# A change to a kernel

A Trainium2 kernel in raw Bass. Each change is traced through the code before it is run; then its result is given, and at the end why.

## The inputs

From the reference program:

~~~python
kernel_name = 'mk_metaformer_d4_conv_nchw128_r2_08458f'
~~~

The reference program's inputs, by name, type and shape:

~~~text
x: float32 [4, 64, 128, 128]
L0_conv_qkv_w: float32 [192, 64]
L0_conv_proj_w: float32 [64, 64]
L0_conv_proj_b: float32 [64]
L0_conv_bias_table: float32 [225, 4]
L0_ffn_gate_w: float32 [32, 64]
L0_ffn_gate_b: float32 [32]
L0_ffn_weight1: float32 [32, 65, 256]
L0_ffn_weight2: float32 [32, 257, 64]
L1_conv_gamma: float32 [64]
L1_conv_beta: float32 [64]
L1_conv_w_lbp: float32 [64, 64, 3, 3]
L1_conv_w_1x1: float32 [64, 64, 1, 1]
L1_conv_b_1x1: float32 [64]
L1_ffn_router_w: float32 [64, 8]
L1_ffn_router_b: float32 [8]
L1_ffn_expert_w: float32 [8, 64, 64]
L1_ffn_expert_b: float32 [8, 64]
L2_conv_kernel_td: float32 [64, 1, 9, 64]
L2_conv_kernel_dt: float32 [64, 1, 9, 64]
L2_conv_kernel_lr: float32 [64, 1, 9, 64]
L2_conv_kernel_rl: float32 [64, 1, 9, 64]
L2_ffn_gate_w: float32 [32, 64]
L2_ffn_gate_b: float32 [32]
L2_ffn_weight1: float32 [32, 65, 256]
L2_ffn_weight2: float32 [32, 257, 64]
L3_conv_w_d: float32 [4, 64, 1, 1, 1]
L3_conv_w_u: float32 [4, 64, 1, 3, 3]
L3_conv_w_r: float32 [4, 64, 1, 3, 3]
L3_conv_w_l: float32 [4, 64, 1, 3, 3]
L3_conv_bn_d: float32 [4, 4, 64]
L3_conv_bn_u: float32 [4, 4, 64]
L3_conv_bn_r: float32 [4, 4, 64]
L3_conv_bn_l: float32 [4, 4, 64]
L3_ffn_router_w: float32 [64, 8]
L3_ffn_router_b: float32 [8]
L3_ffn_expert_w: float32 [8, 64, 64]
L3_ffn_expert_b: float32 [8, 64]
~~~

## The kernel

This version passes the check below. Parts that the changes do not touch are left out, as marked.

~~~python
import numpy as np
import concourse.bass as bass
from concourse import mybir
from contextlib import ExitStack
FP32 = mybir.dt.float32
ALU = mybir.AluOpType
ACT = mybir.ActivationFunctionType
AX = mybir.AxisListType
B, C, H, W = 4, 64, 128, 128
S = H * W
class Link:
    def __init__(self, eng, sem):
        self.eng, self.sem, self.base, self.n = eng, sem, 0, 0
# ... lines 14 to 17 left out
    def mark(self, ins):
        ins.then_inc(self.sem, 1)
        self.n += 1
        return self.n
    def until(self, n):
        self.eng.wait_ge(self.sem, self.base + n)
    def enter(self, i, per_iteration):
        self.start, self.per = self.base + self.n, per_iteration
        self.base, self.n = self.start + i * per_iteration, 0
    def leave(self, iterations):
        assert self.n == self.per, (self.n, self.per)
        self.base, self.n = self.start + iterations * self.per, 0
class Arena:
# ... lines 31 to 36 left out
    def sb(self, name, shape, dt=FP32):
        return self.ctx.enter_context(self.nc.sbuf_tensor(f"{self.stage}_{name}", shape, dt))
    def ps(self, name, shape, dt=FP32):
        return self.ctx.enter_context(self.nc.psum_tensor(f"{self.stage}_{name}", shape, dt))
    def sem(self, name):
        self.sems.append(self.nc.alloc_semaphore(name=f"{self.stage}_{name}"))
        return self.sems[-1]
def eye(pool, link, m):
    link(pool.memset(m, 0.0))
    link(pool.affine_select(out=m, in_=m, compare_op=ALU.not_equal, fill=1.0, base=0,
                            pattern=[[-1, 128]], channel_multiplier=1))
# ... lines 48 to 69 left out
def stage_window_attention(nc, x, qkv_w, proj_w, proj_b, bias_table, tok):
    WS, NH, SHIFT = 8, 4, 4
    STEP = 4
    NSTEP = W // WS // STEP
    T = STEP * WS * WS
    STRIPS = H // WS
    NX = 4
# ... lines 77 to 96 left out
        bias = a.sb("bias", [128, 2, 2, NH, 64])
        cut = a.sb("cut", [128, 3, 64])
        xs = a.sb("xs", [128, NX, 8, 128])
# ... lines 100 to 102 left out
        qs = a.sb("qs", [128, STEP, 2, 64])
        ks = a.sb("ks", [128, NH, T])
        vs = a.sb("vs", [128, NSTEP, STEP, 128])
# ... lines 106 to 126 left out
        x_in = [a.sem(f"x_in{i}") for i in range(NX)]
# ... lines 128 to 156 left out
        stored = [a.sem(f"stored{i}") for i in range(2)]
# ... lines 158 to 564 left out
def stage_choice_ffn(nc, stage, tok, gate_w, gate_b, weight1, weight2):
    E, K, HID = 32, 8, 256
    TS = 8
    TILE = 128 * TS
    NT = S // TILE
    EPS = 1e-5
    POOL_SCALES = (1, 3)
    with ExitStack() as ctx:
# ... lines 573 to 585 left out
        xs = a.sb("xs", [128, B, TS, C])
# ... lines 587 to 592 left out
        at = a.sb("at", [128, K], U32)
# ... lines 594 to 600 left out
        rows = a.sb("rows", [128, K, C])
# ... lines 602 to 611 left out
        same = a.sb("same", [128, 2, K, 128])
# ... lines 613 to 620 left out
        pC = a.ps("pC", [128, 512])
# ... lines 622 to 631 left out
        x_in = [a.sem(f"x_in{i}") for i in range(B)]
# ... lines 633 to 669 left out
        def _(sp):
# ... lines 671 to 686 left out
        def _(pool):
# ... lines 688 to 723 left out
        def _(dve):
# ... lines 725 to 740 left out
            def scale(t, b, n):
# ... lines 742 to 794 left out
        def _(act):
# ... lines 796 to 809 left out
            def save_logits(t, b, n):
# ... lines 811 to 814 left out
                for m in range(2):
                    act.activation(out[:, m, :, :], pG[m][:, :].rearrange("q (j p) -> q j p", p=128), ACT.Identity,
                                   bias=gb[:, 0:1]).then_inc(logits_saved, 1)
# ... lines 818 to 836 left out
        def _(pe):
# ... lines 838 to 887 left out
            for j in range(K):
# ... lines 889 to 892 left out
                for k in range(j, K):
                    m = same_before[:, j % 2, :] if k == j else same[:, j % 2, k, :]
                    ins = pe.matmul(pB[:, k:k + 1], m, ones[:, 0:1], start=(j == 0 and k == 0), stop=(k == j),
                                    skip_group_check=True)
                ins.then_inc(summed, 1)
def stage_conv_bn(nc, tok, gamma, beta, w_lbp, w_1x1, b_1x1):
    TS = 8
    TILE = 128 * TS
    R, P2 = TILE // W, W // 2
    NT = S // TILE
    EPS_LN, EPS_BN = 1e-6, 1e-5
    POOL_SCALES = (1, 3)
    with ExitStack() as ctx:
# ... lines 906 to 910 left out
        bias = a.sb("bias", [128, 1, 2, C])
# ... lines 912 to 920 left out
        xs = a.sb("xs", [128, B, TS, C])
# ... lines 922 to 931 left out
        pC = [a.ps(f"pC{i}", [128, 512]) for i in range(2)]
# ... lines 933 to 941 left out
        x_in = [a.sem(f"x_in{i}") for i in range(B)]
# ... lines 943 to 960 left out
        conv_ready = a.sem("conv_ready")
        y_ready = a.sem("y_ready")
        mixed = a.sem("mixed")
        sum_ready = a.sem("sum_ready")
        stored = [a.sem(f"stored{i}") for i in range(2)]
# ... lines 966 to 968 left out
        def over_strips(eng, body, link=None, per=0):
# ... lines 970 to 986 left out
        def _(sp):
# ... lines 988 to 990 left out
            for p in range(2):
                part = slice(64 * p, 64 * p + 64)
# ... lines 993 to 1021 left out
        def _(pool):
# ... lines 1023 to 1037 left out
            for k in (0, 64, -64):
                link(pool.affine_select(out=halves[:, :], in_=halves[:, :], compare_op=ALU.not_equal, fill=0.5,
                                        base=k, pattern=[[-1, 128]], channel_multiplier=1))
# ... lines 1041 to 1062 left out
        def _(dve):
# ... lines 1064 to 1075 left out
            for m, pi, po, tap in parity_blocks(3, 1):
                rows, cols = slice(64 * pi, 64 * pi + 64), slice(64 * po, 64 * po + 64)
# ... lines 1078 to 1088 left out
            def scale(t, b, n):
# ... lines 1090 to 1114 left out
            def add_relu(b, i, n, par):
                dve.wait_ge(conv_ready, n + 3)
                dve.wait_ge(mixed, n + 1)
                dve.scalar_tensor_tensor(y[:, par, :, :].rearrange("p r w -> p (r w)"), pC[par][:, :], 0.0,
                                         u_flat(b, i), ALU.max, ALU.add).then_inc(y_ready, 1)
            def u_flat(b, i):
                return u[:, :, :, :].rearrange("p b r w -> p (b r w)")[:, bass.ds((b * H + i * R) * P2, R * P2)]
            def add_rest(n, par):
                dve.wait_ge(mixed, n + 3)
                dve.wait_ge(r_biased, n + 1)
                dve.wait_ge(stored[par], 8 * (n - par) + 16)
                dve.tensor_tensor(h[:, par, :, :].rearrange("p t c -> p (t c)"),
                                  xs[:, par, :, :].rearrange("p t c -> p (t c)"), pY[par][:, :], ALU.add).then_inc(sum_ready, 1)
# ... lines 1128 to 1132 left out
        def _(act):
# ... lines 1134 to 1138 left out
            def root(t, b, n):
                s = st[:, b, 1, :]
                act.wait_ge(var_ready, n + 3)
                act.activation(s, s, ACT.Sqrt, bias=eps[:, 0:1], scale=1.0 / C).then_inc(std_ready, 1)
            def save(t, b, n):
                act.wait_ge(h_turned, n + 5)
                dst = u[:, b, bass.ds(t * R, R), :].rearrange("q r (a j) -> q j r a", j=TS // 2)
# ... lines 1146 to 1149 left out
            act.activation(mv[:, 4:5], pC[1][:, 0:1], ACT.Sqrt, bias=eps[:, 1:2]).then_inc(bn_std, 1)
            act.wait_ge(bn_ready, 1)
            def normalise(b, i, n, par, top, bottom):
                act.wait_ge(conv_ready, n + 1)
                r0, r1 = int(top), R + 2 - int(bottom)
                kw = dict(bias=mv[:, 5:6], scale=mv[:, 4:5])
# ... lines 1156 to 1159 left out
                src = u[:, b, bass.ds(i * R + r0 - 1, r1 - r0), :]
                act.activation(xn[:, par, r0:r1, :], src, ACT.Identity, **kw)
                for p in range(2):
                    rows = slice(64 * p, 64 * p + 64)
# ... lines 1164 to 1170 left out
        def _(pe):
# ... lines 1172 to 1177 left out
            pe.transpose(pC[0][:, 0:128], w1_rows[:, :], ident[:, :]).then_inc(w_turned, 1)
# ... lines 1179 to 1181 left out
            pe.sem_inc(y_ready, 1)
            pe.sem_inc(mixed, 2)
            pe.sem_inc(conv_ready, 1)
# ... lines 1185 to 1192 left out
            for k in range(2):
                pe.wait_ge(mean_in, k + 1)
                pe.matmul(pC[k][:, 0:1], halves[:, :], mv[:, k:k + 1], start=True, stop=True).then_inc(mean_out, 1)
            def convolve(n, par):
                pe.wait_ge(xn_ready, n + 1)
                pe.wait_ge(y_ready, n + 1)
                for k in range(3):
                    for beside, src in enumerate((xn, xb)):
                        ins = pe.matmul(pC[par][:, :], wc[:, k, beside, :], src[:, par, k:k + R, :],
                                        start=(k == 0 and not beside), stop=(k == 2 and beside == 1))
                ins.then_inc(conv_ready, 1)
            def mix(n, par):
                pe.wait_ge(y_ready, n + 3)
# ... lines 1206 to 1212 left out
            with pe.Fori(0, B * NT // 2 - 1) as t:
# ... lines 1214 to 1226 left out
def since(eng, sem, value):
    if not isinstance(value, int) or value > 0:
        eng.wait_ge(sem, value)
def stage_top2_ffn(nc, stage, tok, router_w, router_b, expert_w, expert_b, gate_rows, rows=None, image=None):
    E = 8
    TS = 8
    J = 2 * TS
    TILE = 128 * TS
    NB = B * S // (2 * TILE)
    EPS = 1e-5
    BIG = 1e30
    XR = 6
    HR = 3
    with ExitStack() as ctx:
# ... lines 1241 to 1247 left out
        xs = a.sb("xs", [128, XR, 2, TS, C] if rows is None else [128, TS, C])
# ... lines 1249 to 1257 left out
        one = a.sb("one", [128, 2, J, E])
# ... lines 1259 to 1267 left out
        y = a.sb("y", [128, 2, 2, TS, C]) if rows is None else None
# ... lines 1269 to 1278 left out
        x_in = [a.sem(f"x_in{i}") for i in range(XR if rows is None else 1)]
# ... lines 1280 to 1302 left out
        y_ready = a.sem("y_ready")
        stored = [a.sem(f"stored{i}") for i in range(2)]
        block = ctx.enter_context(nc.Block())
        def over_beats(eng, body, link=None, per=0):
# ... lines 1307 to 1309 left out
            with eng.Fori(0, loops) as t:
# ... lines 1311 to 1316 left out
            for n in range(2 + 6 * loops, NB):
                body(Beat(n, n % 6, n // 6))
        def tokens(m):
# ... lines 1320 to 1326 stand in the diff
            return rows.rearrange("p c b w -> p (b w) c")[:, bass.ds(m.n * J + TS * i, TS), :]
        def y_of(m, i):
            v = y[:, m.k % 2, i, :, :] if rows is None else x_of(m, i)
            return v.rearrange("p (s q) c -> p q s c", s=2)
        @block.sync
        def _(sp):
# ... lines 1333 to 1335 left out
            sp.dma_start(rl, router_w[C - 1:C, :].rearrange("a e -> (a e)").partition_broadcast(128)).then_inc(w_in, 16)
            for q in range(4):
                two = expert_w[2 * q:2 * q + 2, :, :]
                sp.dma_start(ew[:, q, :], two.rearrange("a d c -> d a c")).then_inc(w_in, 16)
                sp.dma_start(el[:, q, :],
                             two[:, C - 1, :].partition_broadcast(C)).then_inc(w_in, 16)
            def load(m):
                since(sp, out_ready, 2 * (m - XR) + 2)
                sp.dma_start(xs[:, m % XR, :, :, :].rearrange("p a j c -> p a (j c)"),
# ... lines 1345 to 1351 stand in the diff
                             gs[:, m % 2, :]).then_inc(g_out[m % 2], 16)
            def spread_gates(m, i):
                sp.wait_ge(g_out[m % 2], 16 * (m // 2 + 1))
                for q in range(4):
                    since(sp, mixed, 8 * (m - 1) + 4 * i + q + 1)
                    src = gate_rows[m, 2 * q:2 * q + 2, 1024 * i:1024 * i + 1024]
                    sp.dma_start(z[:, i, q, :], src.partition_broadcast(C)).then_inc(g_in[i][q], 16)
            def store(m):
                if rows is None:
                    sp.wait_ge(y_ready, 2 * m + 2)
                    sp.dma_start(tokens(m), y[:, m % 2, :, :, :].rearrange("p a j c -> p a (j c)")).then_inc(stored[m % 2], 16)
                elif (m + 1) * J % W == 0:
# ... lines 1364 to 1371 stand in the diff
            sp.wait_ge(w_cut, 1)
            sp.dma_start(rw[126:127, 0:E], router_b.rearrange("(a e) -> a e", a=1)).then_inc(b_in, 16)
            sp.dma_start(ew[126:128, :, :], expert_b.rearrange("(q a) c -> a q c", a=2)).then_inc(b_in, 16)
            if rows is not None:
# ... lines 1376 to 1380 left out
            for n in range(NB):
                if rows is None and XR <= n + 4 < NB:
                    load(n + 4)
                if rows is not None and 2 * n + 7 < 2 * NB:
# ... lines 1385 to 1390 left out
                if rows is not None and 2 * n + 8 < 2 * NB:
# ... lines 1392 to 1394 left out
            store(NB - 1)
            if rows is None:
# ... lines 1397 to 1403 stand in the diff
            pool.memset(eps[:, :], EPS)
            pool.memset(rw[:, :], 0.0)
            pool.memset(h[:, :, :, :, :], 1.0)
            eye(pool, link, ident[:, :])
            pool.iota(order_i[:, :], pattern=[[-1, E]], base=E, channel_multiplier=0).then_inc(const_ready, 1)
            if rows is not None:
                def join(m):
                    for i in range(2):
                        pool.wait_ge(x_in[0], 32 * m.n + 16 * i + 16)
                        pool.tensor_tensor(x_of(m, i), x_of(m, i), xs[:, :, :], ALU.add).then_inc(joined, 1)
                over_beats(pool, join)
        @block.vector
        def _(dve):
# ... lines 1417 to 1424 left out
            def stats(m):
                if rows is None:
                    dve.wait_ge(x_in[m.k], m.q * 16 + 16)
# ... lines 1428 to 1498 left out
        def _(act):
            act.wait_ge(const_ready, 1)
            def root(m):
                act.wait_ge(var_ready, m.n + 1)
                act.activation(mom[:, 2, :], mom[:, 2, :], ACT.Sqrt, bias=eps[:, 0:1], scale=1.0 / C).then_inc(std_ready, 1)
            def normalise(m, i):
# ... lines 1505 to 1507 left out
                for j in range(TS):
                    at = slice(TS * i + j, TS * i + j + 1)
                    ins = act.activation(h[:, i, j, 0:C - 1, :], bcast(x[:, j, 0:C - 1], C - 1, 2), ACT.Identity,
                                         bias=nm[:, m.k % 2, at], scale=sd[:, m.k % 2, at])
# ... lines 1512 to 1532 left out
            def finish(m, i):
# ... lines 1534 to 1537 left out
                act.activation(y_of(m, i), pY[i][:, :].rearrange("p (q s c) -> p q s c", q=4, s=2),
                               ACT.Copy).then_inc(y_ready, 1)
# ... lines 1540 to 1579 left out
        def _(pe):
# ... lines 1581 to 1655 left out
def stage_sweeps(nc, tok, kernels):
    TS = 8
    TILE = 128 * TS
    R, P2 = TILE // W, W // 2
    NT = S // TILE
    KW = 9
    PAD = 2
    EPS = 1e-6
    STEPS = H - 1
    BL = 8
    NB = W // BL
    POOL_SCALES = (1, 3)
    with ExitStack() as ctx:
# ... lines 1669 to 1675 left out
        xs = a.sb("xs", [128, B, TS, C])
# ... lines 1677 to 1680 left out
        row = [[a.sb(f"row{p}{c}", [128, 2, P2 + 2 * PAD]) for c in range(2)] for p in range(2)]
# ... lines 1682 to 1685 left out
        pC = [a.ps(f"pC{i}", [128, 512]) for i in range(2)]
# ... lines 1687 to 1694 left out
        x_in = [a.sem(f"x_in{i}") for i in range(B)]
# ... lines 1696 to 1706 left out
        conv_ready = [a.sem(f"conv_ready{c}") for c in range(2)]
# ... lines 1708 to 1715 left out
        stored = [a.sem(f"stored{i}") for i in range(2)]
# ... lines 1717 to 1725 left out
        def over_steps(eng, sweep, body):
            g0 = sweep * STEPS
            par0 = FIRST[sweep]
            def at(t, k):
# ... lines 1730 to 1755 left out
        def _(sp):
# ... lines 1757 to 1766 left out
            def load(w0, buf):
                for c in range(2):
                    for m in range(2):
                        sp.dma_start(xw[:, buf, c, m, :, :], block_rows(c, w0)[:, m, :, :]).then_inc(w_loaded[buf], 16)
            def store(i, w0, buf):
                for c in range(2):
                    sp.wait_ge(added[c], BL * (i + 1) + 1)
                    for m in range(2):
                        sp.dma_start(block_rows(c, w0)[:, m, :, :], xw[:, buf, c, m, :, :]).then_inc(stored[buf], 16)
            load(W - BL, 0)
            load(W - 2 * BL, 1)
            with sp.Fori(0, NB // 2 - 1) as t:
                for buf in range(2):
                    w0 = t * (-2 * BL) + (W - BL * (1 + buf))
                    w2 = t * (-2 * BL) + (W - BL * (3 + buf))
                    store(2 * t + buf, w0, buf)
                    sp.wait_ge(stored[buf], 64 * (t + 1))
# ... lines 1784 to 1786 left out
            for buf in range(2):
                sp.wait_ge(stored[buf], 64 * NB // 2)
        @block.gpsimd
        def _(pool):
# ... lines 1791 to 1807 left out
            def center(t, b, n):
                pool.wait_ge(mean_ready, n + 1)
                pool.wait_ge(h_turned, n + 1)
                pool.tensor_tensor(h[:, b, :, :], xs[:, b, :, :], bcast(st[:, b, 0, :], TS), ALU.subtract).then_inc(centered, 1)
# ... lines 1812 to 1818 left out
        def _(dve):
            link = Link(dve, dve_done)
            dve.wait_ge(const_ready, 1)
            for s in range(4):
# ... lines 1823 to 1830 left out
                for m, pi, po, tap in parity_blocks(KW, KW // 2):
                    rows, cols = slice(64 * pi, 64 * pi + 64), slice(64 * po, 64 * po + 64)
# ... lines 1833 to 1835 left out
            def total(t, b, n):
                dve.wait_ge(x_in[b], 16 * (t + 1))
                dve.tensor_reduce(st[:, b, 0, :], xs[:, b, :, :], AX.X, ALU.add).then_inc(total_ready, 1)
# ... lines 1839 to 1844 left out
            def scale(t, b, n):
# ... lines 1846 to 1852 left out
            def make(sweep, c, i, g, par, r=None):
                dve.wait_ge(conv_ready[c], g)
# ... lines 1855 to 1862 left out
            for sweep in range(3):
                if sweep != 1:
                    for c in range(2):
# ... lines 1866 to 1868 left out
                        dve.tensor_copy(row[0][c][:, :, PAD:PAD + P2], line(sweep, c, 0 if sweep == 0 else (0, 0))).then_inc(row_ready[c], 1)
                over_steps(dve, sweep, lambda i, g, par: [make(sweep, c, i, g, par) for c in range(2)])
                if sweep == 1:
                    for c in range(2):
                        dve.wait_ge(saved[c], 2 * STEPS + 2)
                    def move(n, k):
                        dve.wait_ge(taken, n + 1)
                        lo = exchange(n, 0, 1)
                        dve.tensor_copy(exchange(n, 1, 0), lo).then_inc(moved, 1)
# ... lines 1878 to 1880 left out
            def add(c, r, s, buf):
                dve.wait_ge(turned[c], r + 1)
                dve.tensor_tensor(xw[:, buf, c, :, BL - 1 - s, :], xw[:, buf, c, :, BL - 1 - s, :],
                                  pT[c][:, 0:128].rearrange("q (m c) -> q m c", m=2), ALU.add).then_inc(added[c], 1)
            def last(i, buf, first):
# ... lines 1886 to 1894 left out
            over_blocks(dve, last)
        @block.scalar
        def _(act):
# ... lines 1898 to 1902 left out
            def root(t, b, n):
                s = st[:, b, 1, :]
                act.wait_ge(var_ready, n + 3)
                act.activation(s, s, ACT.Sqrt, bias=eps[:, 0:1], scale=1.0 / C).then_inc(std_ready, 1)
            def save(t, b, n):
                act.wait_ge(h_turned, n + 5)
                dst = y[:, b, bass.ds(t * R, R), :].rearrange("q r (a j) -> q j r a", j=TS // 2)
                act.activation(dst, pH[b % 2][:, :].rearrange("q (j r a) -> q j r a", j=TS // 2, r=R),
                               ACT.Copy).then_inc(u_saved, 1)
            pipelined(act, NT, [(root, 1), (square, 2), (save, -1)])
            def save_row(sweep, c, i, g, par, firsts):
                act.wait_ge(row_ready[c], g + firsts)
                act.activation(line(sweep, c, i), row[par][c][:, :, PAD:PAD + P2], ACT.Copy).then_inc(saved[c], 1)
            for sweep in range(3):
                firsts = 2 if sweep == 2 else 1
                over_steps(act, sweep, lambda i, g, par: [save_row(sweep, c, i, g, par, firsts) for c in range(2)])
                if sweep == 1:
# ... lines 1920 to 1928 left out
                    with act.Fori(0, CHUNKS // 2 - 1) as t:
# ... lines 1930 to 1935 left out
            def pack(i, buf, first):
                for s in range(BL):
                    r, par = BL * i + s, (FIRST[3] + s) % 2
                    for c in range(2):
# ... lines 1940 to 1942 left out
                        act.activation(packed[par][c][:, :, :], row[par][c][:, :, PAD:PAD + P2],
# ... lines 1944 to 1946 left out
        def _(pe):
# ... lines 1948 to 1969 left out
            def conv(sweep, c, g, par, firsts):
                pe.wait_ge(row_ready[c], g - 1 + firsts)
                for m in range(5):
                    ins = pe.matmul(pC[c][:, 0:2 * P2], wc[:, sweep, m, :], row[1 - par][c][:, :, m:m + P2],
                                    start=(m == 0), stop=(m == 4))
                ins.then_inc(conv_ready[c], 1)
            for sweep in range(3):
                firsts = 2 if sweep == 2 else 1
                over_steps(pe, sweep, lambda i, g, par: [conv(sweep, c, g, par, firsts) for c in range(2)])
# ... lines 1979 to 1983 left out
            def last(i, buf, first):
                for s in range(BL + 1):
                    if s < BL and not (first and s == 0):
                        for c in range(2):
                            conv(3, c, 3 * STEPS + BL * i + s, (FIRST[3] + s) % 2, 2)
                    if s > 0:
# ... lines 1990 to 2033 stand in the diff
        x_in = [a.sem(f"x_in{i}") for i in range(B)]
        total_ready = a.sem("total_ready")
        mean_ready = a.sem("mean_ready")
        inverted = a.sem("inverted")
        centered = a.sem("centered")
        squared = a.sem("squared")
# ... lines 2040 to 2084 stand in the diff
            for s in relu_ready:
# ... lines 2086 to 2106 stand in the diff
            pool.sem_inc(var_ready, 2)
            def center(t, b, n):
                pool.wait_ge(mean_ready, n + 1)
                pool.wait_ge(y_ready, n + 1)
# ... lines 2111 to 2131 stand in the diff
            dve.wait_ge(bn_std, 1)
            link(dve.reciprocal(var, var))
            link(dve.tensor_tensor(gam, gam, var, ALU.mult))
            link(dve.tensor_tensor(mean, mean, gam, ALU.mult))
# ... lines 2136 to 2142 stand in the diff
            def mean(t, b, n):
                dve.wait_ge(total_ready, n + 1)
                dve.tensor_scalar(st[:, b, 0, :], st[:, b, 0, :], 1.0 / C, None, ALU.mult).then_inc(mean_ready, 1)
# ... lines 2146 to 2148 left out
            def scale(t, b, n):
                s = st[:, b, 1, :]
                dve.wait_ge(std_ready, n + 1)
                dve.reciprocal(s, s).then_inc(inverted, 1)
                dve.wait_ge(inverted, n + 1)
# ... lines 2154 to 2201 stand in the diff
                act.wait_ge(centered, n + 5)
                act.wait_ge(var_ready, n + 1)
                act.activation(sq[:, b % 2, :, :], h[:, b, :, :], ACT.Square).then_inc(squared, 1)
            def root(t, b, n):
                s = st[:, b, 1, :]
                act.wait_ge(var_ready, n + 3)
# ... lines 2208 to 2246 stand in the diff
    gate_rows = nc.dram_tensor("gate_rows", (32, 8, 2048), FP32, kind="Internal").ap()
    stage_window_attention(nc, p["x"], p["L0_conv_qkv_w"], p["L0_conv_proj_w"], p["L0_conv_proj_b"],
                           p["L0_conv_bias_table"], tok)
    stage_choice_ffn(nc, "c0", tok, *(p["L0_ffn_" + n] for n in ("gate_w", "gate_b", "weight1", "weight2")))
    stage_conv_bn(nc, tok, *(p["L1_conv_" + n] for n in ("gamma", "beta", "w_lbp", "w_1x1", "b_1x1")))
# ... lines 2252 to 2260 stand in the diff
    import numpy as _np
    import concourse.bacc as _bacc
    from concourse import mybir as _mybir
# ... lines 2264 to 2266 left out
    for name, value in inputs.items():
        a = _np.ascontiguousarray(value)
        arrays[f"in_{name}"] = a
        params[name] = nc.dram_tensor(f"in_{name}", a.shape, _mybir.dt.from_np(a.dtype), kind="ExternalInput").ap()
    out = nc.dram_tensor("out", (B, C, H, W), _mybir.dt.float32, kind="ExternalOutput").ap()
# ... lines 2272 to 2274 left out
~~~

## The check

Each version is built for the chip and then run in the instruction-level simulator with its race detector on. The run must end, and the outputs must be finite and agree with the reference within bounds. A version can fail by a data race, a semaphore race, a deadlock, NaN or inf, wrong values, a read of memory that it has not written, or a refusal by the build. The simulator fills memory that was never written with NaN and refuses most reads of bytes that still belong to an earlier tile. The race detector takes semaphore waits and drains, with what follows from them, as order. Queue order serves between TensorE's matmuls and transposes, except in the row-tile case below; on another engine it does not order a compute instruction's write after an earlier compute instruction's read, whatever the distance. It also counts as data races, when nothing orders them, two engines on one PSUM bank and 32-partition quadrant, reads included; two matmuls from different row tiles of one tiling mode into one bank and quadrant; and two Pool instructions in which different Q7 cores both read or both write the same 16 partitions, the cores being counted from each operand's start partition. A wait on an engine's compute instruction covers its earlier compute instructions. Most reads of SBUF or PSUM bytes last written under another tensor's name are refused, padding included.

## Change 1, to the kernel above

~~~diff
--- before.py
+++ after.py
@@ -1320,7 +1320,8 @@
             return tok[m * 2 * TILE:(m + 1) * 2 * TILE, :].rearrange("(a p j) c -> p a (j c)", a=2, j=TS)
         def tokens_of_columns(t):
             b, w0 = t * TS // W, t * TS % W
-            return tok[b * S:(b + 1) * S, :].rearrange("(h w) c -> h w c", h=H)[:, w0:w0 + TS, :]
+            v = tok[b * S:(b + 1) * S, :].rearrange("(r s w) c -> s r w c", s=2, w=W)
+            return v[:, :, w0:w0 + TS, :].rearrange("s r t c -> s r (t c)")
         def x_of(m, i):
             if rows is None:
                 return xs[:, m.k, i, :, :]
@@ -1345,7 +1346,7 @@
                              tokens(m)).then_inc(x_in[m % XR], 16)
             def load_columns(t):
                 since(sp, joined, t)
-                sp.dma_start(xs[:, :, :], tokens_of_columns(t)).then_inc(x_in[0], 16)
+                sp.dma_start(xs[:, :, :].rearrange("p t c -> p (t c)"), tokens_of_columns(t)).then_inc(x_in[0], 16)
             def keep_gates(m):
                 sp.wait_ge(gs_saved, m + 1)
                 sp.dma_start(gate_rows[m, :, :].rearrange("e (j p) -> (e j) p", p=128),
@@ -1364,8 +1365,10 @@
                     b = m * J // W
                     sp.wait_ge(y_ready, 2 * m + 2)
                     for cs in (slice(16 * i, 16 * i + 16) for i in range(4)):
-                        dst = image[b:b + 1, cs, :, :].rearrange("a c h w -> h (a c) w")
-                        sp.dma_start(dst, rows[:, cs, b:b + 1, :].rearrange("p c a w -> p c (a w)")).then_inc(stored[0], 16)
+                        dst = image[b:b + 1, cs, :, :].rearrange("a c (r s) w -> s r (a c) w", s=2)
+                        for s in range(2):
+                            src = rows[H // 2 * s:H // 2 * (s + 1), cs, b:b + 1, :].rearrange("p c a w -> p c (a w)")
+                            sp.dma_start(dst[s], src).then_inc(stored[0], 16)
             if rows is None:
                 for m in range(XR):
                     load(m)
@@ -1397,7 +1400,7 @@
                 for i in range(2):
                     sp.wait_ge(stored[i], 16 * (NB // 2))
             else:
-                sp.wait_ge(stored[0], 16 * 4 * B)
+                sp.wait_ge(stored[0], 16 * 8 * B)
         @block.gpsimd
         def _(pool):
             link = Link(pool, pool_done)
@@ -1990,44 +1993,48 @@
                         for c in range(2):
                             turn_out(c, BL * i + s - 1, (FIRST[3] + s - 1) % 2)
             over_blocks(pe, last)
-def stage_spread(nc, tok, w_d, w_dirs, bns, y):
+def stage_spread(nc, tok, w_d, w_dirs, bns, y, windows):
     IT = 4
     NC = 4
     TS = 8
     NT = W // TS
+    NV = 3 * IT
+    SLOTS = 3
+    R = H // 2
     EPS_LN, EPS_BN = 1e-6, 1e-3
     SHIFTS = [H // 2 ** (IT - i) for i in range(IT)]
-    UP = [(2, -s, 0) for s in SHIFTS]
-    RIGHT = [(4, 0, s) for s in SHIFTS]
-    LEFT = [(8, 0, -s) for s in SHIFTS]
-    CONVS = UP + RIGHT + LEFT
-    NP = 9 * len(CONVS) + 8 * IT
-    SC, BI = 9 * len(CONVS), 9 * len(CONVS) + 4 * IT
+    SC, BI, NP = 0, 4 * IT, 8 * IT
+    ITS = 4 * IT
+    GROUPS = C // NC
     with ExitStack() as ctx:
         a = Arena(nc, ctx, "sp")
         eps = a.sb("eps", [128, 2])
         par = a.sb("par", [128, C, NP])
         roll = a.sb("roll", [128, IT, 128])
-        diag = a.sb("diag", [128, IT + 2, 3, 128])
-        cur = a.sb("cur", [128, NC, NP])
-        work = a.sb("work", [128, 7168])
+        work = a.sb("work", [128, 6144])
+        bands = a.sb("bands", [128, 2 * SLOTS * NC * 4 * R])
+        taps = a.sb("taps", [C, 3, IT, 9])
         st = a.sb("st", [128, B, 2, TS])
         xs = work[:, 0:2048].rearrange("p (n t c) -> p n t c", n=B, t=TS)
         h = work[:, 2048:4096].rearrange("p (n t c) -> p n t c", n=B, t=TS)
         sq = work[:, 4096:5120].rearrange("p (n t c) -> p n t c", n=2, t=TS)
-        x = work[:, 0:2048].rearrange("p (q n) -> p q n", q=NC)
-        rel = work[:, 2048:4096].rearrange("p (q n) -> p q n", q=NC)
-        band = work[:, 4096:7168].rearrange("p (q n k m) -> p q n k m", q=NC, n=2, k=3)
+        x = [work[:, 2048 * k:2048 * k + 2048].rearrange("p (q n) -> p q n", q=NC) for k in range(2)]
+        rel = work[:, 4096:6144].rearrange("p (q n) -> p q n", q=NC)
+        hankel, band = (bands[:, SLOTS * NC * 4 * R * k:SLOTS * NC * 4 * R * (k + 1)].rearrange(
+            "p (s n) -> p s n", s=SLOTS) for k in range(2))
+        vs = bands[0:C + 1, :].rearrange("c (d i k m) -> c d i k m", d=3, i=IT, k=4)
         raw = y[:, :, :, :].rearrange("p c b w -> p (c b w)")
-        NW9 = IT * C * 9
-        raw_w = [raw[:, NW9 * d:NW9 * (d + 1)] for d in range(3)]
-        raw_bn = raw[:, 3 * NW9:3 * NW9 + 4 * IT * 4 * C].rearrange("p (d i k c) -> p d i k c", d=4, i=IT, k=4)
-        raw_d = raw[:, 3 * NW9 + 16 * IT * C:3 * NW9 + 17 * IT * C].rearrange("p (i c) -> p i c", i=IT)
+        raw_bn = raw[:, 0:16 * IT * C].rearrange("p (d i k c) -> p d i k c", d=4, i=IT, k=4)
+        raw_d = raw[:, 16 * IT * C:17 * IT * C].rearrange("p (i c) -> p i c", i=IT)
         pC = [a.ps(f"pC{i}", [128, 512]) for i in range(NC)]
         pool_done = a.sem("pool_done")
         dve_done = a.sem("dve_done")
         const_ready = a.sem("const_ready")
         p_in = a.sem("p_in")
+        taps_in = a.sem("taps_in")
+        vs_clear = a.sem("vs_clear")
+        vs_ready = a.sem("vs_ready")
+        v_out = a.sem("v_out")
         bn_var = a.sem("bn_var")
         bn_std = a.sem("bn_std")
         par_ready = a.sem("par_ready")
@@ -2040,45 +2047,66 @@
         var_ready = a.sem("var_ready")
         std_ready = a.sem("std_ready")
         y_ready = a.sem("y_ready")
-        cur_ready = a.sem("cur_ready")
-        band_ready = [a.sem(f"band_ready{i}") for i in range(NC)]
+        band_in = [a.sem(f"band_in{i}") for i in range(SLOTS)]
+        band_ready = [a.sem(f"band_ready{i}") for i in range(SLOTS)]
         x_ready = [a.sem(f"x_ready{i}") for i in range(NC)]
         conv_ready = [a.sem(f"conv_ready{i}") for i in range(NC)]
         relu_ready = [a.sem(f"relu_ready{i}") for i in range(NC)]
         block = ctx.enter_context(nc.Block())
-        ITS = 4 * IT
-        GROUPS = C // NC
         def tokens(b, t):
-            v = tok[b * S:b * S + S, :].rearrange("(h w) c -> h w c", h=H)
-            return v[:, bass.ds(t * TS, TS), :].rearrange("h t c -> h (t c)")
+            v = tok[b * S:b * S + S, :].rearrange("(r s w) c -> s r w c", r=R, s=2)
+            return v[:, :, bass.ds(t * TS, TS), :].rearrange("s r t c -> s r (t c)")
         def columns(n, b, t):
             v = y[:, :, bass.ds(b, 1), bass.ds(TS * t, TS)]
             return v.rearrange("p c a w -> p (a w) c")
         def channel(g, q):
             return y[:, bass.ds(NC * g + q, 1), :, :].rearrange("p a b w -> p (a b w)")
-        def spans(dil, kw, roll_w):
-            d, s = dil * (kw - 1), roll_w % W
-            lo, hi, cut = max(0, -d), min(W, W - d), W - d - s
-            return [(p, q, (p + d + s) % W) for p, q in ((lo, min(hi, cut)), (max(lo, cut), hi)) if p < q]
-        def dve_adds(i):
-            return 0 if i >= IT else 2 if i > 0 else NC
-        def add(eng, g, i, q):
-            src = x[:, q, :] if i > 0 else channel(g, q)
-            out = x[:, q, :] if i < ITS - 1 else channel(g, q)
-            return eng.tensor_tensor(out, src, rel[:, q, :], ALU.add)
+        def x_before(g, i, q):
+            return channel(g, q) if i == 0 else x[(i // IT) % 2][:, q, :]
+        def row_parts(j):
+            return [(0, R)] if j >= IT else [(0, R - SHIFTS[j] // 2), (R - SHIFTS[j] // 2, R)]
+        def bands_before(slot, j):
+            return 16 * sum(2 * len(row_parts(k)) for k in range(j) if k % SLOTS == slot)
+        def spans(j, step):
+            n = (32, 16, 8)[j // IT]
+            s = (0, SHIFTS[j % IT] // 8, -(SHIFTS[j % IT] // 16))[j // IT]
+            lo, hi = max(0, -step), min(n, n - step)
+            cut = n - (step + s) % n if (step + s) % n else n
+            if (step + s) < 0 and -(step + s) < n:
+                cut = -(step + s)
+            parts = [(p, e) for p, e in ((lo, min(hi, cut)), (max(lo, cut), hi)) if p < e]
+            return n, [(p, e, (p + step + s) % n) for p, e in parts]
         @block.sync
         def _(sp):
             for d in range(3):
-                sp.dma_start(raw_w[d], w_dirs[d].rearrange("i c a k m -> (i c a k m)").partition_broadcast(128)).then_inc(p_in, 16)
+                sp.dma_start(taps[:, d, :, :], w_dirs[d].rearrange("i c a k m -> c i (a k m)")).then_inc(taps_in, 16)
             for d in range(4):
                 sp.dma_start(raw_bn[:, d, :, :, :].rearrange("p i k c -> p (i k c)"),
                              bns[d].rearrange("i k c -> (i k c)").partition_broadcast(128)).then_inc(p_in, 16)
             sp.dma_start(raw_d[:, :, :].rearrange("p i c -> p (i c)"),
                          w_d.rearrange("i c a k m -> (i c a k m)").partition_broadcast(128)).then_inc(p_in, 16)
+            sp.wait_ge(vs_ready, 1)
+            sp.dma_start(windows.rearrange("v c k m -> c v (k m)"),
+                         vs[:, :, :, :, :].rearrange("c d i k m -> c (d i) (k m)")).then_inc(v_out, 16)
             with sp.Fori(0, NT) as t:
                 for b in range(B):
                     sp.wait_ge(centered, B * t + b + 1)
                     sp.dma_start(xs[:, b, :, :].rearrange("p t c -> p (t c)"), tokens(b, t)).then_inc(x_in[b], 16)
+            def load_band(g, j):
+                slot = j % SLOTS
+                for q in range(2):
+                    for lo, hi in row_parts(j):
+                        row = (lo + (SHIFTS[j] // 2 if j < IT else 0)) % R
+                        at = ((j * (C + 1) + NC * g) * 4 + q) * 2 * R + row
+                        src = bass.AP(windows.tensor, at, [[1, hi - lo], [2 * R, 4 * NC], [1, R]])
+                        sp.dma_start(hankel[R * q + lo:R * q + hi, slot, :].rearrange("p (k m) -> p k m", m=R),
+                                     src).then_inc(band_in[slot], 16)
+            sp.wait_ge(v_out, 16)
+            for g in range(GROUPS):
+                for j in range(NV):
+                    if NV * g + j >= SLOTS:
+                        sp.wait_ge(band_ready[j % SLOTS], (NV * g + j) // SLOTS)
+                    load_band(g, j)
         @block.gpsimd
         def _(pool):
             link = Link(pool, pool_done)
@@ -2086,21 +2114,19 @@
                 pool.sem_inc(s, 1)
             for s in x_ready:
                 pool.sem_inc(s, 1)
+            for s in conv_ready:
+                pool.sem_inc(s, SLOTS)
             pool.memset(eps[:, 0:1], EPS_LN)
             pool.memset(eps[:, 1:2], EPS_BN)
+            pool.memset(bands[0:C + 1, :], 0.0).then_inc(vs_clear, 1)
             link(pool.memset(roll[:, :, :], 0.0))
-            link(pool.memset(diag[:, :, :, :], 0.0))
             def set_diagonal(m, c0, c1, k):
                 link(pool.affine_select(out=m[:, c0:c1], in_=m[:, c0:c1], compare_op=ALU.not_equal, fill=1.0,
                                         base=-c0 - k, pattern=[[-1, c1 - c0]], channel_multiplier=1))
             for i, s in enumerate(SHIFTS):
-                for k in (s, s - H):
-                    set_diagonal(roll[:, i, :], 0, H, k)
-            for i, (dil, s) in enumerate([(d, s) for d, s, _ in UP] + [(RIGHT[0][0], 0), (LEFT[0][0], 0)]):
-                for kh in range(3):
-                    e = dil * (kh - 1)
-                    for k in {e + s, e + s + H if s else e}:
-                        set_diagonal(diag[:, i, kh, :], max(0, -e), min(H, H - e), k)
+                for c0 in (0, R):
+                    set_diagonal(roll[:, i, :], c0, c0 + R - s // 2, s // 2)
+                    set_diagonal(roll[:, i, :], c0 + R - s // 2, c0 + R, s // 2 - R)
             pool.sem_inc(const_ready, 1)
             pool.sem_inc(centered, 4)
             pool.sem_inc(y_ready, 4)
@@ -2111,21 +2137,33 @@
                 pool.tensor_tensor(h[:, b, :, :], xs[:, b, :, :], bcast(st[:, b, 0, :], TS),
                                    ALU.subtract).then_inc(centered, 1)
             pipelined(pool, NT, [(center, 3)])
-            pool.wait_ge(y_ready, B * NT + 4)
+            def turn_over(g, j):
+                slot, n = j % SLOTS, 4 * R if j == 2 * IT else 3 * R
+                pool.wait_ge(band_in[slot], g * bands_before(slot, NV) + bands_before(slot, j + 1))
+                for q in range(NC):
+                    pool.wait_ge(conv_ready[q], ITS * g + j + 1 + (IT if j >= SLOTS else 0))
+                src, dst = (v[:, slot, :].rearrange("p (q n) -> p q n", q=NC) for v in (hankel, band))
+                pool.tensor_copy(dst[:, :, 0:n], src[:, :, 0:n][:, :, ::-1]).then_inc(band_ready[slot], 1)
             with pool.Fori(0, GROUPS) as g:
-                for i in range(ITS):
-                    for q in range(dve_adds(i), NC):
-                        pool.wait_ge(relu_ready[q], ITS * g + i + 2)
-                        add(pool, g, i, q).then_inc(x_ready[q], 1)
+                for j in range(NV):
+                    turn_over(g, j)
         @block.vector
         def _(dve):
             link = Link(dve, dve_done)
-            dve.wait_ge(p_in, 16 * 8)
-            taps = par[:, :, 0:SC].rearrange("p c (d i k) -> p d i c k", d=3, i=IT)
+            dve.wait_ge(vs_clear, 1)
+            dve.wait_ge(taps_in, 16 * 3)
             for d in range(3):
-                w = raw_w[d].rearrange("p (i c k) -> p i c k", i=IT, c=C)
-                for i in range(IT):
-                    dve.tensor_copy(taps[:, d, i, :, :], w[:, i, :, :])
+                dil = (1, 2, 4)[d]
+                i0 = 1 if d == 2 else 0
+                for kh in range(3):
+                    at = R - 1 + dil * (kh - 1)
+                    w = taps[:, d, :, 3 * kh:3 * kh + 3]
+                    dve.tensor_copy(vs[0:C, d, i0:IT, 0:3, at], w[:, i0:IT, :])
+                    ins = dve.tensor_copy(vs[0:C, d, i0:IT, 3, at], w[:, i0:IT, 0])
+                    if d == 2:
+                        ins = dve.tensor_copy(vs[0:C, d, 0, 1:4, at], w[:, 0, :])
+            ins.then_inc(vs_ready, 1)
+            dve.wait_ge(p_in, 16 * 5)
             scale_v = par[:, :, SC:BI].rearrange("p c (d i) -> p d i c", d=4)
             bias_v = par[:, :, BI:NP].rearrange("p c (d i) -> p d i c", d=4)
             gam, bet, mean, var = (raw_bn[:, :, :, k, :] for k in range(4))
@@ -2136,7 +2174,7 @@
             link(dve.tensor_tensor(bet, bet, mean, ALU.subtract))
             link(dve.tensor_scalar(bias_v, bet, 2.0, None, ALU.mult))
             link(dve.tensor_scalar(scale_v, gam, 2.0, None, ALU.mult))
-            link(dve.tensor_tensor(scale_v[:, 0, :, :], scale_v[:, 0, :, :], raw_d, ALU.mult))
+            dve.tensor_tensor(scale_v[:, 0, :, :], scale_v[:, 0, :, :], raw_d, ALU.mult).then_inc(par_ready, 1)
             def total(t, b, n):
                 dve.wait_ge(x_in[b], 16 * (t + 1))
                 dve.tensor_reduce(st[:, b, 0, :], xs[:, b, :, :], AX.X, ALU.add).then_inc(total_ready, 1)
@@ -2154,48 +2192,31 @@
                 dve.tensor_tensor(columns(n, b, t), h[:, b, :, :], bcast(s, TS), ALU.mult).then_inc(y_ready, 1)
             pipelined(dve, NT, [(total, 3), (variance, 1), (mean, 3), (scale, 0)])
             dve.wait_ge(y_ready, B * NT + 4)
-            def build(q, i, g):
-                conv = i - IT
-                d, n = (conv if conv < IT else IT + (conv - IT) // IT), i % 2
-                if i > IT + 1:
-                    dve.wait_ge(conv_ready[q], ITS * g + i - 1)
-                written = []
-                for kh in range(3):
-                    for kw in range(3):
-                        m = band[:, q, n, kw, :]
-                        tap = 9 * conv + 3 * kh + kw
-                        w = cur[:, q, tap:tap + 1]
-                        if kh > 0:
-                            link.until(written[3 * kh - 3 + kw])
-                            ins = dve.scalar_tensor_tensor(m, diag[:, d, kh, :], w, m, ALU.mult, ALU.add)
-                        else:
-                            ins = dve.tensor_scalar(m, diag[:, d, kh, :], w, None, ALU.mult)
-                        if kh < 2:
-                            written.append(link.mark(ins))
-                ins.then_inc(band_ready[q], 1)
-            PER = 6 * NC * 3 * IT
-            start = link.base + link.n
+            def add(g, i, q):
+                old, new = x_before(g, i, q), x[((i + 1) // IT) % 2][:, q, :] if i < ITS - 1 else channel(g, q)
+                if i % IT < IT - 1:
+                    return dve.tensor_tensor(new, old, rel[:, q, :], ALU.add)
+                was = {IT - 1: "p (b m s k) -> p s b k m", 2 * IT - 1: "p (b k m s) -> p s b k m",
+                       3 * IT - 1: "p (b k m s) -> p s b k m", 4 * IT - 1: "p (b s k m) -> p s b k m"}[i]
+                now = {IT - 1: "p (b s k m) -> p s b k m", 2 * IT - 1: "p (b s k m) -> p s b k m",
+                       3 * IT - 1: "p (b s k m) -> p s b k m", 4 * IT - 1: "p (b m s k) -> p s b k m"}[i]
+                groups, low = {IT - 1: (B, 2), 2 * IT - 1: (2 * B, 2), 3 * IT - 1: (2 * B, 4), 4 * IT - 1: (B, 8)}[i]
+                src, inc = (v.rearrange(was, b=groups, s=2, k=low) for v in (old, rel[:, q, :]))
+                dst = new.rearrange(now, b=groups, s=2, k=low)
+                for here in range(2):
+                    for there in range(2):
+                        p, o = slice(R * here, R * here + R), slice(R * there, R * there + R)
+                        ins = dve.tensor_tensor(dst[o, here], src[p, there], inc[p, there], ALU.add)
+                return ins
             with dve.Fori(0, GROUPS) as g:
-                link.base, link.n = start + g * PER, 0
-                for q in range(NC):
-                    dve.wait_ge(relu_ready[q], ITS * g + 1)
-                    dve.tensor_copy(cur[:, q, :], par[:, bass.ds(NC * g + q, 1), :].rearrange(
-                        "p a n -> p (a n)")).then_inc(cur_ready, 1)
-                dve.wait_ge(cur_ready, NC * g + NC)
-                for i in range(IT):
-                    for q in range(dve_adds(i)):
+                for i in range(ITS):
+                    for q in range(NC):
                         dve.wait_ge(relu_ready[q], ITS * g + i + 2)
-                        add(dve, g, i, q).then_inc(x_ready[q], 1)
-                    build(i, IT, g)
-                for i in range(IT + 1, ITS):
-                    for q in range(NC):
-                        build(q, i, g)
-                assert link.n == PER
-            link.base, link.n = start + GROUPS * PER, 0
+                        add(g, i, q).then_inc(x_ready[q], 1)
         @block.scalar
         def _(act):
             act.wait_ge(const_ready, 1)
-            act.wait_ge(p_in, 16 * 8)
+            act.wait_ge(p_in, 16 * 5)
             var = raw_bn[:, :, :, 3, :]
             act.activation(var, var, ACT.Sqrt, bias=eps[:, 1:2]).then_inc(bn_std, 1)
             def square(t, b, n):
@@ -2208,39 +2229,84 @@
                 act.activation(s, s, ACT.Sqrt, bias=eps[:, 0:1], scale=1.0 / C).then_inc(std_ready, 1)
             pipelined(act, NT, [(root, 1), (square, 2)])
             act.wait_ge(y_ready, B * NT + 4)
-            with act.Fori(0, GROUPS) as g:
-                act.wait_ge(cur_ready, NC * g + NC)
+            act.wait_ge(par_ready, 1)
+            for g in range(GROUPS):
                 for i in range(ITS):
                     for q in range(NC):
-                        act.wait_ge(conv_ready[q], ITS * g + i + 1)
+                        act.wait_ge(conv_ready[q], ITS * g + i + 1 + SLOTS)
                         if i == 0:
                             act.wait_ge(x_ready[q], ITS * g + 1)
-                        act.activation(rel[:, q, :], pC[q][:, :], ACT.Relu, bias=cur[:, q, BI + i:BI + i + 1],
-                                       scale=cur[:, q, SC + i:SC + i + 1]).then_inc(relu_ready[q], 1)
+                        c = NC * g + q
+                        act.activation(rel[:, q, :], pC[q][:, :], ACT.Relu, bias=par[:, c, BI + i:BI + i + 1],
+                                       scale=par[:, c, SC + i:SC + i + 1]).then_inc(relu_ready[q], 1)
         @block.tensor
         def _(pe):
             pe.wait_ge(const_ready, 1)
             pe.wait_ge(y_ready, B * NT + 4)
+            def band_of(q, j):
+                return band[:, j % SLOTS, 4 * R * q:4 * R * (q + 1)]
+            def product(q, j, v, rows, to, weights, part, **flags):
+                n, (lo, hi, at) = part
+                out = pC[q][to, :].rearrange("p (a n) -> p a n", n=n)
+                cols = v[rows, :].rearrange("p (a n) -> p a n", n=n)
+                return pe.matmul(out[:, :, lo:hi], band_of(q, j)[rows, weights], cols[:, :, at:at + hi - lo],
+                                 skip_group_check=True, **flags)
+            whole, low, high = slice(0, 128), slice(0, R), slice(R, 128)
+            def ready(g, i, q):
+                j = i - IT
+                pe.wait_ge(x_ready[q], ITS * g + i + 1)
+                pe.wait_ge(band_ready[j % SLOTS], NV // SLOTS * g + j // SLOTS + 1)
+            def centre(g, i, q):
+                j = i - IT
+                n, parts = spans(j, 0)
+                for k, part in enumerate(parts):
+                    product(q, j, x[(i // IT) % 2][:, q, :], whole, whole, slice(R, 3 * R), (n, part), start=(k == 0), stop=False)
+            def edge(i, q, step):
+                j = i - IT
+                rows, to = (high, low) if step < 0 else (low, high)
+                n, parts = spans(j, step)
+                last = []
+                for k, part in enumerate(parts):
+                    last.append((j, x[(i // IT) % 2][:, q, :], rows, to, slice(0, R), (n, part)))
+                return last
+            def conv_pair(g, i, qs):
+                for q in qs:
+                    ready(g, i, q)
+                    centre(g, i, q)
+                for steps in ((-1, 1), (1, -1)):
+                    lists = [edge(i, q, d) for q, d in zip(qs, steps)]
+                    most = max(len(v) for v in lists)
+                    for k in range(most):
+                        for q, d, v in zip(qs, steps, lists):
+                            if k < len(v):
+                                final = steps == (1, -1) and k == len(v) - 1
+                                ins = product(q, *v[k], start=False, stop=final)
+                                if final:
+                                    ins.then_inc(conv_ready[q], 1)
+            def conv_across(g, i, q):
+                j, v = i - IT, x[(i // IT) % 2][:, q, :]
+                ready(g, i, q)
+                here, there = slice(0, 128), slice(128, 256)
+                product(q, j, v, whole, whole, here, (8, (0, 7, 0)), start=True, stop=False)
+                product(q, j, v, low, whole, here, (8, (7, 8, 7)), start=False, stop=False)
+                product(q, j, v, high, whole, there, (8, (0, 1, 7)), start=False, stop=False)
+                product(q, j, v, whole, whole, there, (8, (1, 8, 0)), start=False, stop=True).then_inc(conv_ready[q], 1)
             with pe.Fori(0, GROUPS) as g:
-                for i in range(ITS):
+                for i in range(IT):
                     for q in range(NC):
                         if i == 0:
                             pe.wait_ge(relu_ready[q], ITS * g + 1)
                         else:
                             pe.wait_ge(x_ready[q], ITS * g + i + 1)
-                        if i < IT:
-                            pe.matmul(pC[q][:, :], roll[:, i, :], x[:, q, :] if i > 0 else channel(g, q), start=True,
-                                      stop=True).then_inc(conv_ready[q], 1)
-                            continue
-                        pe.wait_ge(band_ready[q], 3 * IT * g + i - IT + 1)
-                        dil, _, s = CONVS[i - IT]
-                        xq = x[:, q, :].rearrange("p (b w) -> p b w", b=B)
-                        out = pC[q][:, :].rearrange("p (b w) -> p b w", b=B)
-                        jobs = [(kw, *piece) for kw in (1, 0, 2) for piece in spans(dil, kw, s)]
-                        for n, (kw, lo, hi, at) in enumerate(jobs):
-                            ins = pe.matmul(out[:, :, lo:hi], band[:, q, i % 2, kw, :], xq[:, :, at:at + hi - lo],
-                                            start=(n == 0), stop=(n == len(jobs) - 1), skip_group_check=True)
-                        ins.then_inc(conv_ready[q], 1)
+                        pe.matmul(pC[q][:, :], roll[:, i, :], x_before(g, i, q), start=True,
+                                  stop=True).then_inc(conv_ready[q], 1)
+                for i in range(IT, ITS):
+                    if i == 3 * IT:
+                        for q in range(NC):
+                            conv_across(g, i, q)
+                    else:
+                        for k in range(0, NC, 2):
+                            conv_pair(g, i, (k, k + 1))
 def build_program(nc, p, out):
     PICKS = 4 * 32 * 8
     tok = nc.dram_tensor("tokens", (B * S + PICKS, C), FP32, kind="Internal").ap()
@@ -2252,9 +2318,10 @@
     stage_top2_ffn(nc, "t1", tok, *(p["L1_ffn_" + n] for n in ("router_w", "router_b", "expert_w", "expert_b")), gate_rows)
     stage_sweeps(nc, tok, [p["L2_conv_kernel_" + n] for n in ("td", "dt", "lr", "rl")])
     stage_choice_ffn(nc, "c2", tok, *(p["L2_ffn_" + n] for n in ("gate_w", "gate_b", "weight1", "weight2")))
+    windows = nc.dram_tensor("windows", (12, C + 1, 4, H), FP32, kind="Internal").ap()
     with nc.sbuf_tensor("passes", [128, C, B, W], FP32) as passes:
         stage_spread(nc, tok, p["L3_conv_w_d"], [p["L3_conv_w_" + n] for n in "url"],
-                     [p["L3_conv_bn_" + n] for n in "durl"], passes)
+                     [p["L3_conv_bn_" + n] for n in "durl"], passes, windows)
         stage_top2_ffn(nc, "t3", tok, *(p["L3_ffn_" + n] for n in ("router_w", "router_b", "expert_w", "expert_b")), gate_rows,
                        rows=passes[:, :, :, :], image=out)
 def kernel(**inputs):
~~~

### Trace

1. Hunks in order.
- `tokens_of_columns`, `load_columns`: image rows split as `(r s w)`, so partition = 64·s + r. Destination `xs` flattened to [128, 512].
- `store`: two DMAs per channel slice, both on `stored[0]`; the final wait becomes `16 * 8 * B`.
- `stage_spread` head: new argument `windows`. `par` shrinks to NP = 32, `work` to 6144. New `bands`, `taps`; views `x[0..1]`, `rel`, `hankel`, `band`, `vs`. `diag` and `cur` go.
- New semaphores: `taps_in`, `vs_clear`, `vs_ready`, `v_out`, `band_in[3]`, `band_ready[3]`.
- sp: `taps` loads, `vs` to `windows`, `load_band` loop.
- pool: `conv_ready` preset by 3, memset of `bands[0:65]`, new `roll`, `turn_over` replaces the adds.
- dve: fills `vs`, raises `par_ready`; the new `add` has partition-crossing `tensor_tensor`.
- act: unrolled, waits on `conv_ready` + 3, reads `par`.
- pe: `product`, `centre`, `edge`, `conv_pair`, `conv_across` into `pC[q]`.
- `build_program`: DRAM `windows` (12, 65, 4, 128).

2. top2 store. Per image, 4 slices × 2 DMAs × 16 = 128; four images give 512 = `16 * 8 * B`. Row h = 2r + s sits on partition 64s + r in both the load and the store. Consistent.

3. Space per partition: `passes` 131072 B, `bands` 2·3·4·4·64 = 6144 floats = 24576 B, `work` 24576, `par` 8192, `roll` 2048, `taps` 432, `st` 256, `eps` 8. The total is 191160 B, about 187 KiB. The Trainium skill's page "SBUF — State Buffer" gives about 208 KiB usable, so it fits. `vs` has m = 6144/48 = 128, which matches `windows`.

4. Writers before readers. `vs` is cleared by the pool memset; dve waits `vs_clear` and `taps_in` 48, writes disjoint elements, and marks the last copy with `vs_ready`. sp waits for that, stores, and waits `v_out` 16 before the first `load_band` overwrites the same bytes. `raw_bn` lives in `y`: `par_ready` is awaited by act only after the first pipelined phase. Can `scale` overwrite `raw_d` in `y` before the unlinked multiply has read it? `raw_d` is elements 4096..4351, which is channel 8, b = 0 and 1, and `columns` writes it on the same engine. A wait on a later dve instruction covers the earlier ones, and `dve.wait_ge(inverted, n + 1)` precedes that write. Closed.

5. Bounds of `src`. For g = 15, j = 11, q = 1: at = ((11·65 + 60)·4 + 1)·128 = 3101·128. The furthest element is +63 + 15·128 + 63, inside row 3116 of 3120. With q = 1 the sixteenth row belongs to the next channel, and channel 64 is the zero pad. In range and written.

6. `band_in` counts. Slot 0 carries j = 0, 3, 6, 9: 4 + 4 + 2 + 2 DMAs = 192 per group. `turn_over(0,0)` waits 64, `turn_over(0,3)` waits 128, `turn_over(1,0)` waits 256. The next load into a slot waits `band_ready[slot] >= (12g + j)//3`: for j = 3 that is 1, the copy of j = 0. One batch per semaphore is in flight at a time, so the wait has one meaning.

7. Pool overwriting `band`. `conv_ready[q]` = 3 + convolutions finished. For j = 3 the wait is 16g + 8, so 16g + 5 are finished, through i = 4 (j = 0), the last user of slot 0. For j = 0, g = 1 the wait is 17, so 14 are finished, through i = 13 (j = 9, slot 0). For j = 2, g = 1: 19, through i = 15. For g = 0, j < 3 the preset meets the wait. No cycle: `conv_pair` for j needs only turn_over j, which needs convolution j − 3. Successive pool copies touch different slots on partitions 0..127, each core on its own 16.

8. Are `band` reads covered? The reversed copy writes 0:192 of each 256, and 0:256 for j = 8. `centre` reads 64:192 and `edge` reads 0:64; `conv_across` (j = 8) reads 0:256. All of it is written in the same trip.

9. act, dve and `rel`. act waits 16g + i + 4, which is convolution i complete. pe started that convolution after `x_ready >= 16g + i + 1`, the add of i − 1, which had read `rel` and followed the Relu that read `pC[q]`. For i = 0, pe waits `relu_ready` and act waits `x_ready`. At i = 0 of the next group, dve writes `x[0]` after convolution 0 of that group, later than all pe reads of it. The roll matmul at i = 0 reads `channel(g, q)` of a fresh group. Ordered.

10. The crossing adds (i = 3, 7, 11, 15). Both inputs start at `p`, so the rule on two SBUF inputs in different quadrants does not apply. The output starts at 0 or 64 with 64 partitions, and has three free dimensions. `dst` is the other `x` buffer or `channel`, never `old`, and the four pieces are disjoint. No printed line makes it illegal.

11. `conv_pair`, i = 4 (j = 0), qs = (0, 1). `spans(0, 0)` gives n = 32 and one part (0, 32, 0); each `centre` is a 128×128 matmul, start set. Then `edge`: `rows, to = (high, low) if step < 0 else (low, high)`, weights 0:64, so K = 64 and M = 64.
- steps (−1, 1): q0 rows high, writes `pC[0]` partitions 0..63; q1 rows low, writes `pC[1]` 64..127.
- steps (1, −1): q0 rows low, writes `pC[0]` 64..127; q1 rows high, writes `pC[1]` 0..63.
Do two row tiles meet in one bank and quadrant? In `pC[0]`, row tile 64 writes quadrants 0–1 and row tile 0 writes quadrants 2–3. On the next trips the assignment is the same. The 128×128 `centre` is another tiling mode. This closes.

12. `conv_across`, i = 12, j = 8, q = 0, first group. The four products all have `to = whole`:
- `whole, whole, here, (8, (0, 7, 0))`, K = 128;
- `low, whole, here, (8, (7, 8, 7))`: K = 64 from partition 0, row tile 0, M = 128, column 7 of each 8;
- `high, whole, there, (8, (0, 1, 7))`: K = 64 from partition 64, row tile 64, M = 128, column 0 of each 8;
- `whole, whole, there`, K = 128.
The second and third have the same tile shape, 64 rows by 128 columns, in different row tiles. Both write `pC[0]`, one 2 KiB bank, on all four quadrants. They are issued back to back with no wait or drain between them; `ready` waits only before the first product. The Trainium skill's page "PSUM — Partial Sum Buffer" states that different row tiles may not access one bank at the same time, that software must synchronise them, and that a different address in the same bank and quadrant still collides. Columns 7 and 0 being disjoint therefore does not help. The check excludes queue order across row tiles and counts this pair as a data race.

13. Accumulation flags. In `centre` and `conv_across` only the first matmul has start set; it clears the bank's bits, and later parts overwrite where clear (column 7) and add where set. That is sound. The index algebra of the bands only affects final values, which are compared after the run.

14. Weighing. Counts, space, initialisation and slot reuse close in steps 2 to 11. The pair in step 12 is unordered on every schedule and is reached in group 0 at i = 12, before any output comparison. A build refusal of the DMA patterns with mismatched rank or of the reversed pool copy would come earlier, but no printed line establishes one. The forecast is a data race on `pC[q]` between the `low` and `high` matmuls of `conv_across`.

Verdict before the run: it fails with a data race (chance of passing: 14 in 100).

### Result

The version failed with a data race.

~~~text
PsumBankConflict: PSUM bank conflict (core 0): PE WRITE(sp_pC0) and the earlier PE WRITE(sp_pC0) both use PSUM bank 0, partitions 0-31, and nothing orders them: the earlier instruction is PE instruction #14635 and engine PE is only synchronized with PE instructions through #14620. PSUM collision: two Tensor Engine matmuls from different row tiles (stationary operands at SBUF partitions 0 and 64, tiling mode 64x128) write the same PSUM bank quadrant (partitions 0-127 and 0-127) without ordering. The PE array runs different row tiles of one tiling mode concurrently; on trn2 this is NRT error 1004 (PSUM_COLLISION) at 4 or more fp32 columns per matmul and silently wrong sums at 1-2 columns.
Prior Instruction I-20081 :  PE Matmult out=[dt.float32@sp_pC0_set+7:[[512, 128], [8, 64]]] in=[dt.float32@sp_work_set+2055:[[6144, 64], [8, 64]], dt.float32@sp_bands_set+5120:[[6144, 64], [1, 128]]] start_tensor_calc=False stop_tensor_calc=False tile_size=(64, 128) tile_position=(0, 0) 
Current Instruction I-20082 :  PE Matmult out=[dt.float32@sp_pC0_set:[[512, 128], [8, 64]]] in=[dt.float32@sp_work_set+395271:[[6144, 64], [8, 64]], dt.float32@sp_bands_set+398464:[[6144, 64], [1, 128]]] start_tensor_calc=False stop_tensor_calc=False tile_size=(64, 128) tile_position=(64, 0) 
~~~

## Trying a fix

Step 12 found it: I-20081 is the `low` product at row position 0, I-20082 the `high` one at 64, both 64x128 into `sp_pC0`, with PE synchronised only through #14620. The repair here is to supply a wait between them on the first one's completion; disjoint columns do not order them.

~~~diff
--- before.py
+++ after.py
@@ -2036,4 +2036,5 @@
         vs_ready = a.sem("vs_ready")
         v_out = a.sem("v_out")
+        crossed = a.sem("crossed")
         bn_var = a.sem("bn_var")
         bn_std = a.sem("bn_std")
@@ -2289,5 +2290,6 @@
                 here, there = slice(0, 128), slice(128, 256)
                 product(q, j, v, whole, whole, here, (8, (0, 7, 0)), start=True, stop=False)
-                product(q, j, v, low, whole, here, (8, (7, 8, 7)), start=False, stop=False)
+                product(q, j, v, low, whole, here, (8, (7, 8, 7)), start=False, stop=False).then_inc(crossed, 1)
+                pe.wait_ge(crossed, NC * g + q + 1)
                 product(q, j, v, high, whole, there, (8, (0, 1, 7)), start=False, stop=False)
                 product(q, j, v, whole, whole, there, (8, (1, 8, 0)), start=False, stop=True).then_inc(conv_ready[q], 1)
~~~

Each `conv_across` adds one to `crossed`, four per group, so `NC * g + q + 1` counts exactly the `low` product just issued. The next increment comes after the wait, so no cycle or semaphore race arises. The pairs in `conv_pair` keep each row tile on its own quadrants and ran before the reported one. What remains is one more semaphore and a later fault that the first may have hidden, above all wrong values from the band algebra. Chance of passing: 80 in 100.

The patched version passed the check.

The run confirms that a wait on `crossed` between the two products passes; it was not run on a chip. This cures the fault: PE issues each `high` product only after the `low` product on the same bank has completed. The forecast's "ran before the reported one" holds in the first group only for i = 4 to 11; the `conv_pair` products of i = 13 to 15 come after it. No other printed place needs the wait.

## Why change 1 failed

The deciding rule is in the Trainium skill's page "PSUM — Partial Sum Buffer": different row tiles must not access one bank at the same time, and software must synchronise them. Before the change `stage_spread` issued only 128-row matmuls, for which queue order serves. A chip would be harmed too: each product writes 64 fp32 columns, and the page gives error 1004 from 4 columns up.

The trace in hindsight. Step 12 decided it, and its pair, tile shape and bank hold. Two statements are false. Step 1 lists `band_ready[3]` among the new semaphores, but the kernel before the change already had `band_ready`, with `NC` = 4 entries; the change resizes it. Step 7 says `conv_pair` "needs only turn_over j", but `ready` also waits `x_ready[q] >= ITS * g + i + 1`, the add of i − 1.

The doubt of step 14 is settled: the build accepted the DMA patterns and the reversed pool copy. Steps 10 and 14 rested on no printed line refusing those operands. The crossing adds of step 10 and the `conv_pair` products of step 11 stand unchanged in the patched version, so the checker accepts them. The trace named no second fault, and the run showed none.

To carry over. When a change splits a contraction into matmuls of fewer than 128 rows that start at different partitions, list each one's tiling mode, row tile, PSUM bank and output quadrants. Two of one tiling mode in different row tiles that share a bank and quadrant must be ordered by more than the queue, for instance by a wait on the first one's completion, or be brought to a full 128-row form. This holds even when their columns are disjoint.
